# A change to a kernel

A Trainium2 kernel in raw Bass. Each change is traced through the code before it is run; then its result is given, and at the end why.

## The inputs

From the reference program:

~~~python
kernel_name = 'mk_adaln_d1_jaxref_r8_2b9be3'
~~~

The reference program's inputs, by name, type and shape:

~~~text
L0_attn_x: float32 [8, 512, 128]
L0_attn_Wq: float32 [128, 128]
L0_attn_bq: float32 [128]
L0_attn_Wk: float32 [128, 128]
L0_attn_bk: float32 [128]
L0_attn_Wv: float32 [128, 128]
L0_attn_bv: float32 [128]
L0_attn_Wp: float32 [128, 128]
L0_attn_bp: float32 [128]
L0_ffn_shared_gate: float32 [256, 128]
L0_ffn_shared_up: float32 [256, 128]
L0_ffn_shared_down: float32 [128, 256]
L0_ffn_gate_w: float32 [8, 128, 256]
L0_ffn_up_w: float32 [8, 128, 256]
L0_ffn_down_w: float32 [8, 256, 128]
L0_ffn_router_w: float32 [8, 128]
L0_ffn_routing_bias: float32 [8]
L0_c: float32 [8, 128]
L0_wmod: float32 [128, 768]
~~~

## The kernel

This version passes the check below. Parts that the changes do not touch are left out, as marked.

~~~python
from contextlib import ExitStack
import concourse.bass as bass
from concourse import mybir
ALU = mybir.AluOpType
ACT = mybir.ActivationFunctionType
AX_X = mybir.AxisListType.X
F32 = mybir.dt.float32
BF16 = mybir.dt.bfloat16
P = 128
B, T, C = 8, 512, 128
H = 16
DH = C // H
TT = T // P
HG = 4
# ... lines 15 to 19 left out
E, I = 8, 256
IC = I // P
# ... lines 22 to 28 left out
U32 = mybir.dt.uint32
I32 = mybir.dt.int32
TOKENS = B * T
K_TOP = 2
REC = C + 2
# ... lines 34 to 50 stand in the diff
    with ctx:
        def sb(name, shape, dt=F32):
            return ctx.enter_context(nc.sbuf_tensor(name, shape, dt))
# ... lines 54 to 57 left out
        st_bank = [psum(f"st{i}", [P, T]) for i in range(2)]
        mx_bank = [psum(f"mx{i}", [P, 2, T]) for i in range(2)]
        pv_bank = psum("pv", [P, T])
        misc = psum("misc", [P, T])
# ... lines 62 to 71 left out
        ident = sb("ident", [P, P])
# ... lines 73 to 99 left out
        h2T = sb("h2T", [P, B * T])
# ... lines 101 to 107 left out
        shared_w = sb("shared_w", [P, 4, P])
# ... lines 109 to 122 left out
        next_row = [sb(f"next_row{i}", [P, E]) for i in range(2)]
# ... lines 124 to 137 left out
        rec = [sb(f"rec{i}", [P, K_TOP, TT, REC]) for i in range(2)]
# ... lines 139 to 159 stand in the diff
        nat = x1_flat[:, 2 * DIRECT * T:2 * DIRECT * T + 6 * C].rearrange("p (j c) -> p j c", c=C)
        direct = [[x1_flat[:, (DIRECT * i + g) * T:(DIRECT * i + g + 1) * T] for g in range(DIRECT)] for i in range(2)]
        silu_s = pt[0][:, 0:IC, :]
# ... lines 163 to 180 stand in the diff
        routed_dram = nc.dram_tensor("routed", (E * REGION + P, REC), F32).ap()
        result_dram = nc.dram_tensor("results", (K_TOP * TOKENS, C), F32).ap()
# ... lines 183 to 216 left out
        rows_ready = sem("rows_ready")
# ... lines 218 to 221 left out
        routed_loaded = sem("routed_loaded")
# ... lines 223 to 225 left out
        misc_free = sem("misc_free")
# ... lines 227 to 242 left out
        s_silu = sem("s_silu")
        s_act = sem("s_act")
        s_down = sem("s_down")
        s_gated = sem("s_gated")
        s_out = sem("s_out")
        table_chain = sem("table_chain")
        early_ready = sem("early_ready")
        tables_ready = sem("tables_ready")
        padding_written = sem("padding_written")
        xu_loaded = [sem(f"xu_loaded{i}") for i in range(RING)]
        xuT_full = sem("xuT_full")
        xuT_ready = sem("xuT_ready")
        gu_full = sem("gu_full")
        silu_ready = sem("silu_ready")
        act_ready = sem("act_ready")
        w_ready = sem("w_ready")
        yu_full = sem("yu_full")
        yu_ready = sem("yu_ready")
        yu_sent = [sem(f"yu_sent{i}") for i in range(RING)]
        results_loaded = [sem(f"results_loaded{i}") for i in range(B)]
# ... lines 263 to 292 left out
            def plus(self, k):
                return Batch(self.const + k, self.it)
        def use(b, what):
            if b.const == -1:
                return BEFORE.index(what)
            if b.const == 0:
                return len(BEFORE) + FIRST.index(what)
            steady = len(BEFORE) + len(FIRST) + min(b.n - 1, B - 3) * len(STEADY)
            if b.const < B - 2:
                return steady + STEADY.index(what)
            if b.const == B - 2:
                return steady + NEXT_TO_LAST.index(what)
            return steady + len(NEXT_TO_LAST) + LAST.index(what)
# ... lines 306 to 310 left out
        AHEAD, B0, B1, B_LAST = Batch(-1), Batch(0), Batch(1), Batch(B - 1)
        def batches(body):
# ... lines 313 to 315 left out
            body(B_LAST, False, True)
        def wide(b, n):
            return b.const == B - 1 and n >= SLOTS // 2
        def score_bank(b, n, hh):
# ... lines 320 to 327 stand in the diff
        def direct_fill(f):
# ... lines 329 to 365 left out
        def load_ones(eng, i):
            eng.dma_start(ks[i][MROW:STACK].rearrange("p h (r c) -> p (h r) c", c=P),
                          ones_bf[MROW:STACK, :].unsqueeze(1).to_broadcast([M_PARTS, H * TT, P])).then_inc(key_ones[i], 16)
        def fill_values(eng, i):
            eng.memset(vs[i][:], 0.0).then_inc(v_cleared[i], 1)
            eng.wait_ge(v_cleared[i], 1)
            eng.memset(value_rows(i, 0)[:, :, :, DH], 1.0).then_inc(v_ready[i], 1)
            eng.memset(value_rows(i, 1)[:, :, :, DH], 1.0).then_inc(v_ready[i], 1)
        def hold(eng, sem_, value):
            eng.wait_ge(sem_, value)
            if eng.engine == nc.gpsimd.engine:
# ... lines 377 to 388 stand in the diff
            sp.dma_start(x_in[:], x[0].rearrange("(p t) c -> p t c", p=P)).then_inc(x_in_loaded, 16)
# ... lines 390 to 397 left out
            sp.dma_start(nat[:, 4:6, :], sh_down.rearrange("c (j i) -> c j i", j=IC)).then_inc(shared_loaded, 16)
# ... lines 399 to 493 left out
            sp.dma_start(weights[:, :, 0:I], gate_w.rearrange("e c i -> c e i")).then_inc(routed_loaded, 16)
            sp.dma_start(weights[:, :, I:2 * I], up_w.rearrange("e c i -> c e i")).then_inc(routed_loaded, 16)
            for j in range(IC):
# ... lines 497 to 524 stand in the diff
            sp.wait_ge(out_stored, 16 * B)
            sp.wait_ge(q_stored, all_stored(B_LAST, 0))
            sp.wait_ge(k_stored, all_stored(B_LAST, 1))
        @block.gpsimd
        def _(pool):
            pool.memset(ident[:], 0.0).then_inc(setup_pool, 1)
            pool.wait_ge(setup_pool, 1)
            pool.affine_select(out=ident[:], in_=ident[:], compare_op=ALU.not_equal, fill=1.0, base=0,
                               pattern=[[-1, P]], channel_multiplier=1).then_inc(consts_ready, 1)
# ... lines 534 to 545 left out
            pool.affine_select(out=earlier_token[:], in_=ones_bf[:], compare_op=ALU.is_gt, fill=0.0, base=0,
                               pattern=[[1, P]], channel_multiplier=-1).then_inc(consts_ready, 1)
# ... lines 548 to 553 left out
            for k in range(RING):
                pool.memset(digit[:, k:k + 1], float(E ** k)).then_inc(consts_ready, 1)
            pool.memset(pad_row[:], 0.0).then_inc(pad_ready, 1)
            pool.wait_ge(pad_ready, 1)
# ... lines 558 to 564 stand in the diff
            pool.iota(home[:], pattern=[[TOKENS, K_TOP], [1, TT]], base=0, channel_multiplier=TT,
                      allow_small_or_imprecise_dtypes=True).then_inc(setup_pool, 1)
            def residual(b):
                ga = mod_now[b.par][:, 0, :]
                pool.wait_ge(mod_loaded[b.par], 16 * (b.half + 1))
                pool.tensor_tensor(bp_ga[:], bp_bc[:], ga, ALU.mult).then_inc(bp_ga_ready, 1)
                pool.tensor_tensor(wp_ga[:], wT[:, 3, :], ga, ALU.mult).then_inc(wp_ga_ready, 1)
# ... lines 572 to 587 left out
            def scatter_rows(b, i):
                k, t = i // TT, i % TT
                pool.indirect_dma_start(out=routed_dram, out_offset=bass.IndirectOffsetOnAxis(ap=row_u[:, k, t:t + 1], axis=0),
                                        in_=rec[b.par][:, k, t, :], in_offset=None).then_inc(scattered, 16)
# ... lines 592 to 600 left out
            def scatter(b):
                hold(pool, rows_ready, b.n + 1)
                for i in range(K_TOP * TT):
                    scatter_rows(b, i)
# ... lines 605 to 629 left out
            scatter(B_LAST.plus(-1))
# ... lines 631 to 647 stand in the diff
            act.dma_start(router_nat[:], router_w).then_inc(c_loaded, 16)
# ... lines 649 to 654 left out
            act.activation(router_T[:], misc[:, B:B + E], ACT.Copy).then_inc(misc_free, 1)
# ... lines 656 to 659 left out
            def project_in(b, done):
                act.wait_ge(misc_full, done + 1)
                nb = b.n % B
                act.activation(hT[:], misc[:], ACT.Identity, bias=mod_T[:, 0, bass.ds(nb, 1)],
                               scale=mod_T[:, 1, bass.ds(nb, 1)]).then_inc(misc_free, 1)
# ... lines 665 to 757 left out
                        evacuate_qk(b.plus(2), 1, use(b, "k"))
# ... lines 759 to 798 stand in the diff
                for t in range(TT):
                    dve.bn_stats(st[:, t, :], src(t)).then_inc(chain, 1)
                for t in range(TT):
                    hold(dve, chain, TT * b.n + t + 1)
                    dve.bn_aggr(mv[:, t, :], st[:, t, :]).then_inc(ready, 1)
# ... lines 804 to 811 left out
            def clean_weights(i):
                pair, base = slice(i, i + 2), 5 * (i // 2)
# ... lines 814 to 829 left out
            def layer_norm2(b):
                normalise(x1_tile(b), mv2, rstd2, rstd2_ready, ln2, ln2_ready, b)
            def maxima(fills):
                for f in fills:
                    b, g, hh, half = fill_of(f)
# ... lines 835 to 880 left out
            def choose(b):
                step = 2 + 2 * TT
# ... lines 883 to 906 left out
            def gate_modulation(done):
# ... lines 908 to 911 left out
                dve.scalar_tensor_tensor(gate_rows, gate_rows, -1.0, gate_rows, ALU.mult, ALU.max).then_inc(gate_chain, 1)
# ... lines 913 to 915 left out
                dve.scalar_tensor_tensor(gate_rows, gate_sign, -1.0, gate_rows, ALU.add, ALU.mult).then_inc(gates_ready, 1)
            count = [0]
            def step(ins):
                count[0] += 1
# ... lines 920 to 977 stand in the diff
            clean_weights(2)
# ... lines 979 to 986 left out
            def body(b, first, last):
                for n in range(SLOTS):
# ... lines 989 to 1015 left out
                        add_router_bias(b.plus(-1), use(b, "lg"))
# ... lines 1017 to 1026 stand in the diff
                        assign_rows(b.plus(-1), use(b, "rank"))
            batches(body)
            def shared_act(b, j):
# ... lines 1030 to 1042 stand in the diff
            shared_act(0, 0)
            normalise_y(B_LAST, YG - 1, use(B_LAST, "y1_last"))
            shared_act(0, 1)
            shared_act(1, 0)
            residual_sum(B_LAST, use(B_LAST, "out_last"))
# ... lines 1048 to 1107 stand in the diff
                ins.then_inc(out_chain, 1)
                dve.wait_ge(out_chain, chained[0])
            def add_results(b):
                dve.wait_ge(results_loaded[b], 16 * K_TOP)
                linked(dve.tensor_tensor(results[b][0], results[b][0], results[b][1], ALU.add))
            def gate_and_add(b):
                r, xb = results[b][0], x1[:, TT * b:TT * (b + 1), :]
                linked(dve.tensor_tensor(r, r, gb_bc[:, b:b + 1, :].to_broadcast([P, TT, C]), ALU.mult))
                dve.tensor_tensor(xb, xb, r, ALU.add).then_inc(out_ready, 1)
            def finish_first(b):
                add_results(b)
                gate_and_add(b)
            def finish(b):
# ... lines 1121 to 1148 stand in the diff
            def transposes(src):
                for t in range(TT):
                    last = pe.transpose(misc[:, t * P:(t + 1) * P], src(t), ident[:])
                return last
            def free(done):
                pe.wait_ge(misc_free, done)
# ... lines 1155 to 1194 left out
            def h2_T(b, done):
                free(done)
                pe.wait_ge(h2_ready, K_TOP * b.n + 1)
                transposes(lambda t: rec[b.par][:, 0, t, 0:C]).then_inc(misc_full, 1)
            def router_logits(done):
                free(done)
                for t in range(TT):
                    last = pe.matmul(misc[:, t * E:(t + 1) * E], h2T_now[:, t * P:(t + 1) * P], router_T[:],
                                     start=True, stop=True)
                last.then_inc(misc_full, 1)
            def ranks(b, done):
                free(done)
                pe.wait_ge(marks_ready, b.n + 1)
                pe.matmul(misc[:, 0:(TT + 1) * E], earlier_token[:], marks[:].rearrange("p t e -> p (t e)"), start=True, stop=True)
                for t in range(TT):
                    last = pe.matmul(misc[:, (t + 1) * E:(TT + 1) * E], ones_bf[:],
                                     marks[:, t:t + 1, :].to_broadcast([P, TT - t, E]), start=False, stop=True,
                                     skip_group_check=True)
                last.then_inc(misc_full, 1)
# ... lines 1214 to 1336 left out
            def body(b, first, last):
                for n in range(SLOTS):
# ... lines 1339 to 1363 left out
                    if n == 15 and not first:
# ... lines 1365 to 1374 stand in the diff
                pe.wait_ge(s_act, IC * (b + 1))
                if b >= 2:
# ... lines 1377 to 1383 stand in the diff
            pe.wait_ge(exp_done, HG * SLOTS * B)
            shared_up(0, 0)
            y_T(B_LAST, YG - 1, use(B_LAST, "y1_last"))
            shared_up(0, 1)
            all_y_T(use(B_LAST, "yT_last"))
            shared_up(1, 0)
# ... lines 1390 to 1443 stand in the diff
        "L0_ffn_gate_w", "L0_ffn_up_w", "L0_ffn_down_w", "L0_ffn_router_w", "L0_ffn_routing_bias",
# ... lines 1445 to 1458 left out
~~~

## The check

Each version is built for the chip and then run in the instruction-level simulator with its race detector on. The run must end, and the outputs must be finite and agree with the reference within bounds. A version can fail by a data race, a semaphore race, a deadlock, NaN or inf, wrong values, a read of memory that it has not written, or a refusal by the build. The simulator fills memory that was never written with NaN and refuses most reads of bytes that still belong to an earlier tile.

## Change 1, to the kernel above

~~~diff
--- before.py
+++ after.py
@@ -34,17 +34,17 @@
 REGION = TOKENS + P
 DIRECT = 1
 DIRECT_FILLS = DIRECT * 2 * HG
-UNITS = K_TOP * TOKENS // P + E
 RING = 8
-MOST_UNITS = K_TOP * TOKENS // P + E - 1
 WRING = 6
-ARING = 4
+ARING = 3
 FAR = 1 << 20
-EARLY = 40
-LATE = UNITS - EARLY
-FIRST_SHARED = 2
-H2T_AT, LOGITS_AT, LIKELIEST_AT, CHOOSE_AT, RANK_AT, SCATTER_AT = 8, 10, 12, 14, 16, 16
-TABLES_AT = 18
+PAIR = 2 * P
+EARLY_PAIRS, LATE_PAIRS = 16, 12
+PAIRS = EARLY_PAIRS + LATE_PAIRS
+UNITS = PAIRS + K_TOP * TOKENS // P + E - 1 - 2 * PAIRS
+LAST_TABLE = (UNITS - PAIRS + RING - 1) // RING * RING + RING - LATE_PAIRS % RING
+TABLE = PAIRS + LAST_TABLE
+FIRST_SHARED = 3
 def adaln_block(nc: bass.Bass, x, Wq, bq, Wk, bk, Wv, bv, Wp, bp, sh_gate, sh_up, sh_down,
                 gate_w, up_w, down_w, router_w, routing_bias, c, wmod, out):
     ctx = ExitStack()
@@ -139,21 +139,22 @@
         x1 = sb("x1", [P, B * TT, C])
         pad_row = sb("pad_row", [P, REC])
         first_row = sb("first_row", [P, E])
-        unit_start = sb("unit_start", [P, UNITS])
+        unit_start = sb("unit_start", [P, 2 * EARLY_PAIRS])
         earlier = sb("earlier", [P, E, E])
         padded = sb("padded", [P, E])
         padded_i = sb("padded_i", [P, E], I32)
         region_end = sb("region_end", [P, E])
         skip = sb("skip", [P, E])
-        taken = sb("taken", [P, E])
-        entered = sb("entered", [P, UNITS, E])
-        skipped = sb("skipped", [P, UNITS, E])
-        unit_f = sb("unit_f", [P, 2, UNITS])
-        unit_row = sb("unit_row", [P, UNITS], I32)
+        taken = [sb(f"taken{i}", [P, E]) for i in range(2)]
+        blocks = sb("blocks", [P, E])
+        entered = sb("entered", [P, LAST_TABLE, E])
+        skipped = sb("skipped", [P, LAST_TABLE, E])
+        unit_f = sb("unit_f", [P, 2, TABLE])
+        unit_row = sb("unit_row", [P, TABLE], I32)
         digit = sb("digit", [P, RING])
-        digits = sb("digits", [P, UNITS // RING, RING])
-        packed_f = sb("packed_f", [P, UNITS // RING])
-        turn_experts = sb("turn_experts", [P, UNITS // RING], I32)
+        digits = sb("digits", [P, TABLE // RING, RING])
+        packed_f = sb("packed_f", [P, TABLE // RING])
+        turn_experts = sb("turn_experts", [P, TABLE // RING], I32)
         end_row = sb("end_row", [P, E], I32)
         bias_direct = sb("bias_direct", [P, DIRECT, 2])
         x1_flat = x1[:].rearrange("p r c -> p (r c)")
@@ -163,18 +164,18 @@
         act_s = pt[1][:].rearrange("p (b j) t -> p b j t", b=2)
         gated = pt[0][:, 2, :].rearrange("p (t c) -> p t c", t=TT)
         odd_q, odd_k = (b[1].rearrange("p h t -> p (h t)").bitcast(F32) for b in (qs, ks))
-        xu = [odd_k[:, i * REC:(i + 1) * REC] for i in range(RING)]
-        y_u = [odd_q[:, i * C:(i + 1) * C] for i in range(RING)]
-        w_u = [xu[i][:, C:C + 1] for i in range(RING)]
-        home_u = sb("home_u", [P, RING], U32)
+        xu = [odd_k[:, 2 * i * REC:2 * (i + 1) * REC].rearrange("p (h c) -> p h c", h=2) for i in range(RING)]
+        y_u = [odd_q[:, 2 * i * C:2 * (i + 1) * C].rearrange("p (h c) -> p h c", h=2) for i in range(RING)]
+        home_u = sb("home_u", [P, RING, 2], U32)
         unit_a = vs[0][:].rearrange("p t h d -> p (t h d)")
         unit_b = vs[1][:].rearrange("p t h d -> p (t h d)")
-        xuT = [unit_a[:, i * P:(i + 1) * P] for i in range(2)]
-        silu_u = [unit_a[:, 2 * P + i * I:2 * P + (i + 1) * I] for i in range(2)]
-        act_u = [unit_b[:, i * I:(i + 1) * I] for i in range(ARING)]
         flat_pt = [b[:].rearrange("p h t -> p (h t)") for b in pt]
-        w_unit = [b[:, o:o + 3 * I] for b, o in ((unit_a, 2 * P + 2 * I), (unit_b, ARING * I), (flat_pt[1], 0), (flat_pt[1], 3 * I),
+        wide_u = IC * PAIR
+        silu_u = [unit_a[:, i * wide_u:(i + 1) * wide_u] for i in range(2)]
+        act_u = [unit_b[:, 0:wide_u], unit_b[:, wide_u:2 * wide_u], flat_pt[1][:, 6 * I:6 * I + wide_u]]
+        w_unit = [b[:, o:o + 3 * I] for b, o in ((unit_a, 2 * wide_u), (unit_b, 2 * wide_u), (flat_pt[1], 0), (flat_pt[1], 3 * I),
                                                  (flat_pt[0], 0), (flat_pt[0], 3 * I))]
+        xuT = [b[:, 2 * wide_u + 3 * I:2 * wide_u + 3 * I + PAIR] for b in (unit_a, unit_b)]
         results = [[(odd_q, odd_k)[b // (B // 2)][:, (2 * (b % (B // 2)) + k) * T:(2 * (b % (B // 2)) + k + 1) * T]
                     .rearrange("p (t c) -> p t c", t=TT) for k in range(K_TOP)] for b in range(B)]
         q_dram = [nc.dram_tensor(f"q_parts{i}", (PARTS, DH, H, T), BF16).ap() for i in range(2)]
@@ -320,8 +321,25 @@
             if wide(b, n) and hh >= 2:
                 return mx_bank[1][:, hh % 2, :]
             return st_bank[hh % 2][:]
-        def y_bank(slot):
-            return (pv_bank[:], mx_bank[1][:, 1, :])[slot % 2][:, 0:C]
+        def halves(u):
+            return 2 if u < PAIRS else 1
+        def sends(slot, before):
+            return sum(halves(u) for u in range(slot, before, RING))
+        def xT_bank(u):
+            return pv_bank[:, 0:halves(u) * P]
+        def up_bank(u, which):
+            return mx_bank[u % 2][:, which, 0:halves(u) * I]
+        def y_bank(u):
+            return st_bank[u % 2][:, 0:halves(u) * C].rearrange("p (h c) -> p h c", h=halves(u))
+        def shared_bank(b, j, which):
+            if b < FIRST_SHARED:
+                return mx_bank[j][:, which, :]
+            turn = (IC * (b - FIRST_SHARED) + j) % 3
+            if turn == 0:
+                return (pv_bank, misc)[which][:]
+            return mx_bank[2 - turn][:, which, :]
+        def down_bank(b):
+            return st_bank[(b + 1) % 2]
         def fill_of(f):
             b, g = f // (2 * HG * G), f // (2 * HG) % G
             return Batch(b), g, f // 2 % HG, f % 2
@@ -377,12 +395,7 @@
                 eng.sem_inc(pool_held, 1)
         result_v = result_dram.rearrange("(k b p t) c -> p k b t c", k=K_TOP, b=B, p=P)
         out_v = out.rearrange("b (p t) c -> p b t c", p=P)
-        OUT_ORDER = (2, 0, 3, 1, 4, 5, 6, 7)
-        def load_results(eng, half):
-            for slot in range(RING):
-                eng.wait_ge(yu_sent[slot], 16 * len(range(slot, MOST_UNITS, RING)))
-            for b in OUT_ORDER:
-                eng.dma_start(results[b][half], result_v[:, half, b]).then_inc(results_loaded[b], 16)
+        OUT_ORDER = (3, 0, 4, 1, 5, 2, 6, 7)
         block = ctx.enter_context(nc.Block())
         @block.sync
         def _(sp):
@@ -497,28 +510,38 @@
                 sp.dma_start(weights[:, :, 2 * I + j * C:2 * I + (j + 1) * C], down_w[:, j * P:(j + 1) * P, :].rearrange("e i c -> i e c")).then_inc(routed_loaded, 16)
             sp.wait_ge(pad_ready, 2)
             sp.dma_start(routed_dram[E * REGION:E * REGION + P, :], pad_row[:]).then_inc(padding_written, 16)
-            def load_unit(u, slot, wait):
-                row = sp.value_load(unit_row[0:1, bass.ds(u, 1)], min_val=0, max_val=E * REGION)
-                if wait:
+            def load_unit(u):
+                slot, rows = u % RING, halves(u) * P
+                row = sp.value_load(unit_row[0:1, bass.ds(u, 1)], min_val=0, max_val=E * REGION + P - rows)
+                if u >= RING:
                     sp.wait_ge(yu_ready, u - RING + 1)
-                sp.dma_start(xu[slot], routed_dram[bass.ds(row, P), :]).then_inc(xu_loaded[slot], 16)
-            def pad_regions():
+                sp.dma_start(xu[slot][:, 0:halves(u), :], routed_dram[bass.ds(row, rows), :].rearrange("(h p) c -> p h c", p=P)
+                             ).then_inc(xu_loaded[slot], 16)
+            def pad_regions(experts):
                 sp.wait_ge(tables_ready, 1)
-                for e in range(E):
+                for e in experts:
                     row = sp.value_load(end_row[0:1, e:e + 1], min_val=e * REGION, max_val=e * REGION + TOKENS)
                     sp.dma_start(routed_dram[bass.ds(row, P), :], pad_row[:]).then_inc(padding_written, 16)
             sp.wait_ge(early_ready, 1)
             sp.wait_ge(rows_free, 2 + B - 2)
             sp.wait_ge(st_full, HG * SLOTS * B)
-            for u in range(MOST_UNITS):
-                if u == EARLY - RING:
-                    pad_regions()
-                if u == EARLY:
+            for u in range(UNITS):
+                if u == 13:
+                    pad_regions(range(0, E // 2))
+                if u == 14:
+                    pad_regions(range(E // 2, E))
+                if u == EARLY_PAIRS:
                     sp.wait_ge(padding_written, 16 * (E + 1))
                     sp.wait_ge(scattered, BATCH_ROWS * B)
                     sp.wait_ge(tables_ready, 2)
-                load_unit(u, u % RING, u >= RING)
-            load_results(sp, 0)
+                if u == PAIRS:
+                    sp.wait_ge(tables_ready, 3)
+                load_unit(u)
+            for slot in range(RING):
+                sp.wait_ge(yu_sent[slot], 16 * sends(slot, UNITS))
+            for b in OUT_ORDER:
+                for k in range(K_TOP):
+                    sp.dma_start(results[b][k], result_v[:, k, b]).then_inc(results_loaded[b], 16)
             for place, b in enumerate(OUT_ORDER):
                 sp.wait_ge(out_ready, place + 1)
                 sp.dma_start(out_v[:, b], x1[:, TT * b:TT * (b + 1), :]).then_inc(out_stored, 16)
@@ -558,7 +581,7 @@
             pool.memset(pad_row[:, C + 1:C + 2], float(FAR)).then_inc(pad_ready, 1)
             pool.iota(first_row[:], pattern=[[REGION, E]], base=0, channel_multiplier=0,
                       allow_small_or_imprecise_dtypes=True).then_inc(consts_ready, 1)
-            pool.iota(unit_start[:], pattern=[[P, UNITS]], base=0, channel_multiplier=0,
+            pool.iota(unit_start[:], pattern=[[P, 2 * EARLY_PAIRS]], base=0, channel_multiplier=0,
                       allow_small_or_imprecise_dtypes=True).then_inc(consts_ready, 1)
             pool.affine_select(out=earlier[:], in_=ones_bf[:, 0:E * E].rearrange("p (e f) -> p e f", e=E), compare_op=ALU.is_gt,
                                fill=0.0, base=0, pattern=[[1, E], [-1, E]], channel_multiplier=0).then_inc(consts_ready, 1)
@@ -631,17 +654,17 @@
             rstd(mv2, ve2, var2_ready, rstd2, rstd2_ready, stats2_ready, B_LAST)
             rows_scattered(B_LAST.plus(-1))
             modulate2(B_LAST)
-            def send_unit(u, slot):
+            def send_unit(u):
+                slot = u % RING
                 hold(pool, yu_ready, u + 1)
-                pool.indirect_dma_start(out=result_dram, out_offset=bass.IndirectOffsetOnAxis(ap=home_u[:, slot:slot + 1], axis=0),
-                                        in_=y_u[slot], in_offset=None, bounds_check=K_TOP * TOKENS - 1,
-                                        oob_is_err=False).then_inc(yu_sent[slot], 16)
-            for u in range(MOST_UNITS):
-                if u == SCATTER_AT:
-                    hold(pool, rows_ready, B)
-                if SCATTER_AT <= u < SCATTER_AT + K_TOP * TT:
-                    scatter_rows(B_LAST, u - SCATTER_AT)
-                send_unit(u, u % RING)
+                for h in range(halves(u)):
+                    pool.indirect_dma_start(out=result_dram, out_offset=bass.IndirectOffsetOnAxis(ap=home_u[:, slot, h:h + 1], axis=0),
+                                            in_=y_u[slot][:, h, :], in_offset=None, bounds_check=K_TOP * TOKENS - 1,
+                                            oob_is_err=False).then_inc(yu_sent[slot], 16)
+            for u in range(UNITS):
+                if u == 4:
+                    scatter(B_LAST)
+                send_unit(u)
         @block.scalar
         def _(act):
             act.dma_start(c_nat[:], c).then_inc(c_loaded, 16)
@@ -759,40 +782,47 @@
             batches(body)
             def shared_silu(b, j):
                 act.wait_ge(s_full, IC * b + j + 1)
-                act.activation(silu_s[:, j, :], mx_bank[j][:, 0, :], ACT.Silu).then_inc(s_silu, 1)
+                if b > FIRST_SHARED:
+                    act.wait_ge(s_act, IC * (b - 1) + j + 1)
+                act.activation(silu_s[:, j, :], shared_bank(b, j, 0), ACT.Silu).then_inc(s_silu, 1)
             evacuate_y(B_LAST, YG - 1)
             shared_silu(0, 0)
             shared_silu(0, 1)
             evacuate_yT(use(B_LAST, "yT_last"))
             shared_silu(1, 0)
             shared_silu(1, 1)
-            def unit_xT(u, slot):
+            shared_silu(2, 0)
+            shared_silu(2, 1)
+            def unit_xT(u):
                 act.wait_ge(xuT_full, u + 1)
-                act.activation(xuT[slot % 2], mx_bank[0][:, slot % 2, 0:P], ACT.Copy).then_inc(xuT_ready, 1)
-            def unit_silu(u, slot):
+                act.activation(xuT[u % 2][:, 0:halves(u) * P], xT_bank(u), ACT.Copy).then_inc(xuT_ready, 1)
+            def unit_silu(u):
                 act.wait_ge(gu_full, u + 1)
-                act.activation(silu_u[slot % 2], st_bank[slot % 2][:, 0:I], ACT.Silu).then_inc(silu_ready, 1)
-            def unit_y(u, slot):
+                act.activation(silu_u[u % 2][:, 0:halves(u) * I], up_bank(u, 0), ACT.Silu).then_inc(silu_ready, 1)
+            def unit_y(u):
                 act.wait_ge(yu_full, u + 1)
-                act.activation(y_u[slot], y_bank(slot), ACT.Copy, scale=w_u[slot]).then_inc(yu_ready, 1)
+                for h in range(halves(u)):
+                    last = act.activation(y_u[u % RING][:, h, :], y_bank(u)[:, h, :], ACT.Copy, scale=xu[u % RING][:, h, C:C + 1])
+                last.then_inc(yu_ready, 1)
             for u in range(2):
-                unit_xT(u, u)
-            for i in range(MOST_UNITS + 2):
-                if i < MOST_UNITS:
-                    unit_silu(i, i % RING)
-                if i + 2 < MOST_UNITS:
-                    unit_xT(i + 2, (i + 2) % RING)
+                unit_xT(u)
+            for i in range(UNITS + 2):
+                if i < UNITS:
+                    unit_silu(i)
+                if i + 2 < UNITS:
+                    unit_xT(i + 2)
+                if i == UNITS + 1:
+                    shared_silu(FIRST_SHARED, 0)
                 if i >= 2:
-                    unit_y(i - 2, (i - 2) % RING)
-                if i == H2T_AT:
+                    unit_y(i - 2)
+                if i == 1:
                     evacuate_h2T(B_LAST, use(B_LAST, "h2T_last"))
-                if i == LOGITS_AT + 1:
+                if i == 3:
                     exp_minus_logits(B_LAST, use(B_LAST, "lg_last"))
-            for b in range(FIRST_SHARED, B):
+            shared_silu(FIRST_SHARED, 1)
+            for b in range(FIRST_SHARED + 1, B):
                 for j in range(IC):
                     shared_silu(b, j)
-                if b == FIRST_SHARED:
-                    load_results(act, 1)
         @block.vector
         def _(dve):
             def stats(src, st, mv, chain, ready, b):
@@ -920,58 +950,82 @@
                 ins.then_inc(table_chain, 1)
                 dve.wait_ge(table_chain, count[0])
             shift_p = P.bit_length() - 1
-            def region_starts():
-                step(dve.tensor_scalar(padded_i[:], padded_i[:], shift_p, shift_p, ALU.logical_shift_right, ALU.logical_shift_left))
-                step(dve.tensor_copy(padded[:], padded_i[:]))
+            def whole_blocks(dst, src, size, extra):
+                shift = size.bit_length() - 1
+                step(dve.tensor_scalar(padded_i[:], src, extra, None, ALU.add))
+                step(dve.tensor_scalar(padded_i[:], padded_i[:], shift, shift, ALU.logical_shift_right, ALU.logical_shift_left))
+                step(dve.tensor_copy(dst, padded_i[:]))
+            def starts():
                 step(dve.tensor_tensor(entered[:, 0:E, :], earlier[:], padded[:].unsqueeze(1).to_broadcast([P, E, E]), ALU.mult))
                 step(dve.tensor_reduce(region_end[:], entered[:, 0:E, :], AX_X, ALU.add))
-            def entered_units(units):
+            def take(rows, into):
+                step(dve.tensor_scalar(into[:], region_end[:], -1.0, float(rows), ALU.mult, ALU.add))
+                step(dve.tensor_scalar(into[:], into[:], 0.0, None, ALU.max))
+                step(dve.tensor_tensor(into[:], into[:], padded[:], ALU.min))
+            def skips(base):
                 step(dve.tensor_tensor(region_end[:], region_end[:], padded[:], ALU.add))
                 step(dve.tensor_scalar(skip[:], padded[:], -1.0, float(REGION), ALU.mult, ALU.add))
+                if base is not None:
+                    step(dve.tensor_tensor(skip[:, 0:E - 1], skip[:, 0:E - 1], base[:, 1:E], ALU.add))
+                    step(dve.tensor_tensor(skip[:, 0:E - 1], skip[:, 0:E - 1], base[:, 0:E - 1], ALU.subtract))
                 step(dve.memset(skip[:, E - 1:E], float(FAR)))
-                step(dve.tensor_tensor(entered[:, 0:units, :], unit_start[:, 0:units].unsqueeze(2).to_broadcast([P, units, E]),
+            def places(first, units, every):
+                begin = unit_start[:, 0:units * every:every]
+                step(dve.tensor_tensor(entered[:, 0:units, :], begin.unsqueeze(2).to_broadcast([P, units, E]),
                                        region_end[:].unsqueeze(1).to_broadcast([P, units, E]), ALU.is_ge))
-            def unit_places(units):
                 step(dve.tensor_tensor(skipped[:, 0:units, :], entered[:, 0:units, :],
                                        skip[:].unsqueeze(1).to_broadcast([P, units, E]), ALU.mult))
-                step(dve.tensor_reduce(unit_f[:, 0, 0:units], skipped[:, 0:units, :], AX_X, ALU.add))
-                step(dve.tensor_reduce(unit_f[:, 1, 0:units], entered[:, 0:units, 0:E - 1], AX_X, ALU.add))
-                step(dve.tensor_tensor(unit_f[:, 0, 0:units], unit_f[:, 0, 0:units], unit_start[:, 0:units], ALU.add))
+                step(dve.tensor_reduce(unit_f[:, 0, first:first + units], skipped[:, 0:units, :], AX_X, ALU.add))
+                step(dve.tensor_reduce(unit_f[:, 1, first:first + units], entered[:, 0:units, 0:E - 1], AX_X, ALU.add))
+                step(dve.tensor_tensor(unit_f[:, 0, first:first + units], unit_f[:, 0, first:first + units], begin, ALU.add))
+            def rows_from(first, units, base, ready):
+                dve.tensor_scalar(unit_row[:, first:first + units], unit_f[:, 0, first:first + units], base, float(E * REGION),
+                                  ALU.add, ALU.min).then_inc(ready, 1)
             def unit_experts(first, units, ready):
                 turns = slice(first // RING, (first + units) // RING)
-                step(dve.tensor_tensor(digits[:, turns, :], unit_f[:, 1, 0:units].rearrange("p (g k) -> p g k", k=RING),
+                step(dve.tensor_tensor(digits[:, turns, :], unit_f[:, 1, first:first + units].rearrange("p (g k) -> p g k", k=RING),
                                        digit[:].unsqueeze(1).to_broadcast([P, units // RING, RING]), ALU.mult))
                 step(dve.tensor_reduce(packed_f[:, turns], digits[:, turns, :], AX_X, ALU.add))
                 dve.tensor_copy(turn_experts[:, turns], packed_f[:, turns]).then_inc(ready, 1)
-            def early_regions():
-                dve.wait_ge(misc_free, use(B_LAST.plus(-1), "rank") + 1)
-                step(dve.tensor_tensor(padded[:], next_row[B % 2][:], first_row[:], ALU.subtract))
-                step(dve.tensor_scalar(padded_i[:], padded[:], 0.0, None, ALU.add))
-                region_starts()
-                step(dve.tensor_scalar(taken[:], region_end[:], -1.0, float(EARLY * P), ALU.mult, ALU.add))
-                step(dve.tensor_scalar(taken[:], taken[:], 0.0, None, ALU.max))
-                step(dve.tensor_tensor(taken[:], taken[:], padded[:], ALU.min))
-            def early_units():
-                entered_units(EARLY)
-                unit_places(EARLY)
-                dve.tensor_scalar(unit_row[:, 0:EARLY], unit_f[:, 0, 0:EARLY], float(E * REGION), None, ALU.min).then_inc(early_ready, 1)
-                unit_experts(0, EARLY, early_ready)
-            def late_regions():
+            def early_tables(part):
+                if part == 0:
+                    dve.wait_ge(misc_free, use(B_LAST.plus(-1), "rank") + 1)
+                    step(dve.tensor_tensor(padded[:], next_row[B % 2][:], first_row[:], ALU.subtract))
+                    whole_blocks(padded[:], padded[:], PAIR, 0.0)
+                if part == 1:
+                    starts()
+                    take(EARLY_PAIRS * PAIR, taken[0])
+                if part == 2:
+                    skips(None)
+                    places(0, EARLY_PAIRS, 2)
+                if part == 3:
+                    rows_from(0, EARLY_PAIRS, 0.0, early_ready)
+                    unit_experts(0, EARLY_PAIRS, early_ready)
+            def late_tables(part):
                 used = next_row[B % 2]
-                dve.wait_ge(misc_free, use(B_LAST, "rank_last") + 1)
-                dve.tensor_copy(end_row[:], used[:]).then_inc(tables_ready, 1)
-                step(dve.tensor_tensor(padded[:], used[:], first_row[:], ALU.subtract))
-                step(dve.tensor_tensor(padded[:], padded[:], taken[:], ALU.subtract))
-                step(dve.tensor_scalar(padded_i[:], padded[:], float(P - 1), None, ALU.add))
-                region_starts()
-            def late_entered():
-                entered_units(LATE)
-                step(dve.tensor_tensor(skip[:, 0:E - 1], skip[:, 0:E - 1], taken[:, 1:E], ALU.add))
-                step(dve.tensor_tensor(skip[:, 0:E - 1], skip[:, 0:E - 1], taken[:, 0:E - 1], ALU.subtract))
-            def late_rows():
-                unit_places(LATE)
-                dve.tensor_scalar(unit_row[:, EARLY:UNITS], unit_f[:, 0, 0:LATE], taken[:, 0:1], float(E * REGION),
-                                  ALU.add, ALU.min).then_inc(tables_ready, 1)
+                if part == 0:
+                    dve.wait_ge(misc_free, use(B_LAST, "rank_last") + 1)
+                    dve.tensor_copy(end_row[:], used[:]).then_inc(tables_ready, 1)
+                    step(dve.tensor_tensor(blocks[:], used[:], first_row[:], ALU.subtract))
+                    step(dve.tensor_tensor(blocks[:], blocks[:], taken[0][:], ALU.subtract))
+                    whole_blocks(blocks[:], blocks[:], P, float(P - 1))
+                    whole_blocks(padded[:], blocks[:], PAIR, 0.0)
+                if part == 1:
+                    starts()
+                    take(LATE_PAIRS * PAIR, taken[1])
+                    skips(taken[0])
+                if part == 2:
+                    places(EARLY_PAIRS, LATE_PAIRS, 2)
+                    rows_from(EARLY_PAIRS, LATE_PAIRS, taken[0][:, 0:1], tables_ready)
+                if part == 3:
+                    step(dve.tensor_tensor(padded[:], blocks[:], taken[1][:], ALU.subtract))
+                    step(dve.tensor_tensor(taken[0][:], taken[0][:], taken[1][:], ALU.add))
+                    starts()
+                    skips(taken[0])
+                if part == 4:
+                    places(PAIRS, LAST_TABLE, 1)
+                    rows_from(PAIRS, LAST_TABLE, taken[0][:, 0:1], tables_ready)
+                    unit_experts(EARLY_PAIRS, TABLE - EARLY_PAIRS, tables_ready)
             stats1(B0)
             layer_norm1(B0)
             clean_weights(0)
@@ -1017,10 +1071,8 @@
                     if n in (13, 14) and not first:
                         (likeliest, choose)[n - 13](b.plus(-1))
                     maxima(fills[1])
-                    if n == 9 and last:
-                        early_regions()
-                    if n == 10 and last:
-                        early_units()
+                    if n in (8, 9, 10, 12) and last:
+                        early_tables((8, 9, 10, 12).index(n))
                     if n == 12 and not last:
                         split_max(b.plus(1), 0, use(b, "m0"))
                     if n == 15 and not first:
@@ -1030,13 +1082,13 @@
                 dve.wait_ge(s_silu, IC * b + j + 1)
                 if b >= 2:
                     dve.wait_ge(s_down, b - 1)
-                dve.tensor_tensor(act_s[:, b % 2, j, :], silu_s[:, j, :], mx_bank[j][:, 1, :], ALU.mult).then_inc(s_act, 1)
+                dve.tensor_tensor(act_s[:, b % 2, j, :], silu_s[:, j, :], shared_bank(b, j, 1), ALU.mult).then_inc(s_act, 1)
             def shared_sum(b):
                 dve.wait_ge(s_down, b + 1)
                 dve.wait_ge(gb_loaded, 16)
-                if b == 1:
+                if b >= 1:
                     dve.wait_ge(s_out, b)
-                dve.tensor_tensor(gated, st_bank[b % 2][:].rearrange("p (t c) -> p t c", t=TT),
+                dve.tensor_tensor(gated, down_bank(b)[:].rearrange("p (t c) -> p t c", t=TT),
                                   gb_bc[:, b:b + 1, :].to_broadcast([P, TT, C]), ALU.mult).then_inc(s_gated, 1)
                 dve.wait_ge(s_gated, b + 1)
                 dve.tensor_tensor(x1[:, TT * b:TT * (b + 1), :], x1[:, TT * b:TT * (b + 1), :], gated, ALU.add).then_inc(s_out, 1)
@@ -1048,60 +1100,58 @@
             stats2(B_LAST)
             shared_act(1, 1)
             shared_sum(0)
-            def unit_rows(u, slot, turn, wait):
-                dve.wait_ge(xu_loaded[slot], 16 * (turn + 1))
-                if wait:
-                    dve.wait_ge(yu_sent[slot], 16 * turn)
-                dve.tensor_copy(home_u[:, slot:slot + 1], xu[slot][:, C + 1:C + 2])
-            def unit_act(u, slot):
+            shared_act(2, 0)
+            def unit_rows(u):
+                slot = u % RING
+                dve.wait_ge(xu_loaded[slot], 16 * (u // RING + 1))
+                if u >= RING:
+                    dve.wait_ge(yu_sent[slot], 16 * sends(slot, u))
+                dve.tensor_copy(home_u[:, slot, 0:halves(u)], xu[slot][:, 0:halves(u), C + 1])
+            def unit_act(u):
                 dve.wait_ge(silu_ready, u + 1)
-                dve.tensor_tensor(act_u[slot % ARING], silu_u[slot % 2], st_bank[slot % 2][:, I:2 * I], ALU.mult).then_inc(act_ready, 1)
+                dve.tensor_tensor(act_u[u % ARING][:, 0:halves(u) * I], silu_u[u % 2][:, 0:halves(u) * I], up_bank(u, 1),
+                                  ALU.mult).then_inc(act_ready, 1)
             def experts_of(turn):
                 return dve.value_load(turn_experts[0:1, bass.ds(turn, 1)], min_val=0, max_val=E ** RING - 1)
-            def unit_weights(u, slot, experts, wait):
+            def unit_weights(u, experts):
+                slot = u % RING
                 shift = E.bit_length() - 1
                 first = dve.snap(dve.to_reg(((experts >> (shift * slot)) & (E - 1)) * (3 * I)), min_val=0, max_val=(E - 1) * 3 * I)
-                if wait:
+                if u >= WRING:
                     dve.wait_ge(yu_full, u - WRING + 1)
                 dve.tensor_copy(w_unit[u % WRING], weights.rearrange("p e i -> p (e i)")[:, bass.ds(first, 3 * I)]).then_inc(w_ready, 1)
             dve.wait_ge(routed_loaded, 64)
             dve.wait_ge(early_ready, 2)
-            experts = [experts_of(0)]
+            experts = experts_of(0)
             for u in range(2):
-                unit_weights(u, u, experts[0], False)
+                unit_weights(u, experts)
+            shared_act(2, 1)
             shared_sum(1)
+            layer_norm2(B_LAST)
             for u in range(2):
-                unit_rows(u, u, 0, False)
-            dve.wait_ge(s_down, FIRST_SHARED)
-            for i in range(MOST_UNITS):
+                unit_rows(u)
+            shared_sum(2)
+            for i in range(UNITS):
                 ahead = i + 2
-                if ahead < MOST_UNITS:
-                    if ahead == EARLY:
-                        dve.wait_ge(tables_ready, 3)
+                if ahead < UNITS:
+                    if ahead == EARLY_PAIRS:
+                        dve.wait_ge(tables_ready, 4)
                     if ahead % RING == 0:
-                        experts = [experts_of(ahead // RING)]
-                    unit_weights(ahead, ahead % RING, experts[0], ahead >= WRING)
-                unit_act(i, i % RING)
-                if ahead < MOST_UNITS:
-                    unit_rows(ahead, ahead % RING, ahead // RING, ahead >= RING)
-                if i == 0:
-                    layer_norm2(B_LAST)
-                if i == LOGITS_AT:
+                        experts = experts_of(ahead // RING)
+                    unit_weights(ahead, experts)
+                unit_act(i)
+                if ahead < UNITS:
+                    unit_rows(ahead)
+                if i == 2:
                     add_router_bias(B_LAST, use(B_LAST, "lg_last"))
-                if i == LIKELIEST_AT:
+                if i == 3:
                     likeliest(B_LAST)
-                if i == CHOOSE_AT:
+                if i == 4:
                     choose(B_LAST)
-                if i == RANK_AT:
+                if i == 6:
                     assign_rows(B_LAST, use(B_LAST, "rank_last"))
-                if i == TABLES_AT:
-                    late_regions()
-                if i == TABLES_AT + 2:
-                    late_entered()
-                if i == TABLES_AT + 4:
-                    late_rows()
-                if i == TABLES_AT + 6:
-                    unit_experts(EARLY, LATE, tables_ready)
+                if i in (7, 8, 9, 10, 11):
+                    late_tables(i - 7)
             chained = [0]
             def linked(ins):
                 chained[0] += 1
@@ -1121,28 +1171,26 @@
                 r = results[b][0]
                 add_results(b)
                 dve.wait_ge(s_down, b + 1)
-                dve.tensor_tensor(r, st_bank[b % 2][:].rearrange("p (t c) -> p t c", t=TT), r, ALU.add).then_inc(s_gated, 1)
+                dve.tensor_tensor(r, down_bank(b)[:].rearrange("p (t c) -> p t c", t=TT), r, ALU.add).then_inc(s_gated, 1)
                 dve.wait_ge(s_gated, b + 1)
                 gate_and_add(b)
-            shared_act(2, 0)
-            shared_act(2, 1)
-            shared_act(3, 0)
-            finish(2)
-            shared_act(3, 1)
-            shared_act(4, 0)
+            for j in range(IC):
+                shared_act(3, j)
+            for j in range(IC):
+                shared_act(4, j)
+            finish(3)
+            for j in range(IC):
+                shared_act(5, j)
             finish_first(0)
-            finish(3)
-            shared_act(4, 1)
-            shared_act(5, 0)
+            finish(4)
+            for j in range(IC):
+                shared_act(6, j)
             finish_first(1)
-            finish(4)
-            shared_act(5, 1)
-            shared_act(6, 0)
             finish(5)
-            shared_act(6, 1)
-            shared_act(7, 0)
+            for j in range(IC):
+                shared_act(7, j)
+            finish_first(2)
             finish(6)
-            shared_act(7, 1)
             finish(7)
         @block.tensor
         def _(pe):
@@ -1365,10 +1413,12 @@
                         ranks(b.plus(-1), use(b, "rank"))
             batches(body)
             def shared_up(b, j):
-                if b >= 1:
+                if 1 <= b < FIRST_SHARED:
                     pe.wait_ge(s_act, IC * (b - 1) + j + 1)
+                if b > FIRST_SHARED + 1 or b == FIRST_SHARED + 1 and j == 1:
+                    pe.wait_ge(s_act, IC * b + j - 2)
                 for which in range(2):
-                    last = pe.matmul(mx_bank[j][:, which, :], shared_w[:, IC * which + j, :], h2T[:, T * b:T * (b + 1)],
+                    last = pe.matmul(shared_bank(b, j, which), shared_w[:, IC * which + j, :], h2T[:, T * b:T * (b + 1)],
                                      start=True, stop=True)
                 last.then_inc(s_full, 1)
             def shared_dn(b):
@@ -1377,7 +1427,7 @@
                     pe.wait_ge(s_gated, b - 1)
                 for t in range(TT):
                     for j in range(IC):
-                        last = pe.matmul(st_bank[b % 2][:, t * P:(t + 1) * P], act_s[:, b % 2, j, t * P:(t + 1) * P],
+                        last = pe.matmul(down_bank(b)[:, t * P:(t + 1) * P], act_s[:, b % 2, j, t * P:(t + 1) * P],
                                          shared_down[:, j, :], start=(j == 0), stop=(j == IC - 1))
                 last.then_inc(s_down, 1)
             products(B_LAST, SLOTS - 1)
@@ -1390,54 +1440,68 @@
             project_out(B_LAST, use(B_LAST, "out_last"))
             shared_up(1, 1)
             shared_dn(0)
-            def unit_T(u, slot, turn):
-                pe.wait_ge(xu_loaded[slot], 16 * (turn + 1))
-                pe.transpose(mx_bank[0][:, slot % 2, 0:P], xu[slot][:, 0:C], ident[:]).then_inc(xuT_full, 1)
-            def unit_up(u, slot, wait):
+            def unit_T(u):
+                slot = u % RING
+                pe.wait_ge(xu_loaded[slot], 16 * (u // RING + 1))
+                if u >= 1:
+                    pe.wait_ge(xuT_ready, u)
+                for h in range(halves(u)):
+                    last = pe.transpose(xT_bank(u)[:, h * P:(h + 1) * P], xu[slot][:, h, 0:C], ident[:])
+                last.then_inc(xuT_full, 1)
+            def unit_up(u):
                 pe.wait_ge(xuT_ready, u + 1)
-                if wait:
+                if u >= 2:
                     pe.wait_ge(act_ready, u - 1)
                 else:
                     pe.wait_ge(w_ready, u + 1)
+                rows = halves(u) * P
                 for m in range(2 * IC):
-                    last = pe.matmul(st_bank[slot % 2][:, m * P:(m + 1) * P], w_unit[u % WRING][:, m * P:(m + 1) * P], xuT[slot % 2],
-                                     start=True, stop=True)
+                    last = pe.matmul(up_bank(u, m // IC)[:, m % IC * rows:(m % IC + 1) * rows], w_unit[u % WRING][:, m * P:(m + 1) * P],
+                                     xuT[u % 2][:, 0:rows], start=True, stop=True)
                 last.then_inc(gu_full, 1)
-            def unit_dn(u, slot, wait):
+            def unit_dn(u):
                 pe.wait_ge(act_ready, u + 1)
-                if wait:
+                if u >= 2:
                     pe.wait_ge(yu_ready, u - 1)
+                else:
+                    pe.wait_ge(s_gated, FIRST_SHARED - 1 + u)
+                for h in range(halves(u)):
+                    for j in range(IC):
+                        first = (j * halves(u) + h) * P
+                        last = pe.matmul(y_bank(u)[:, h, :], act_u[u % ARING][:, first:first + P],
+                                         w_unit[u % WRING][:, 2 * I + j * C:2 * I + (j + 1) * C], start=(j == 0), stop=(j == IC - 1))
+                last.then_inc(yu_full, 1)
+            shared_up(2, 0)
+            shared_up(2, 1)
+            shared_dn(1)
+            unit_T(0)
+            shared_dn(2)
+            unit_T(1)
+            pe.wait_ge(routed_loaded, 64)
+            for i in range(UNITS + 2):
+                if i < UNITS:
+                    unit_up(i)
+                if i + 2 < UNITS:
+                    unit_T(i + 2)
+                if i == UNITS + 1:
+                    pe.wait_ge(misc_free, use(B_LAST, "rank_last") + 1)
+                    shared_up(FIRST_SHARED, 0)
+                if i >= 2:
+                    unit_dn(i - 2)
+                if i == 1:
+                    h2_T(B_LAST, use(B_LAST, "h2T_last"))
+                if i == 2:
+                    router_logits(use(B_LAST, "lg_last"))
+                if i == 6:
+                    ranks(B_LAST, use(B_LAST, "rank_last"))
+            shared_up(FIRST_SHARED, 1)
+            for j in range(IC):
+                shared_up(FIRST_SHARED + 1, j)
+            shared_dn(FIRST_SHARED)
+            for b in range(FIRST_SHARED + 2, B):
                 for j in range(IC):
-                    last = pe.matmul(y_bank(slot), act_u[slot % ARING][:, j * P:(j + 1) * P],
-                                     w_unit[u % WRING][:, 2 * I + j * C:2 * I + (j + 1) * C], start=(j == 0), stop=(j == IC - 1))
-                last.then_inc(yu_full, 1)
-            pe.wait_ge(s_act, IC * (FIRST_SHARED - 1) + 1)
-            for u in range(2):
-                unit_T(u, u, 0)
-            shared_dn(1)
-            pe.wait_ge(routed_loaded, 64)
-            for i in range(MOST_UNITS + 2):
-                if i < 2:
-                    pe.wait_ge(s_gated, FIRST_SHARED - 1 + i)
-                if i < MOST_UNITS:
-                    unit_up(i, i % RING, i >= 2)
-                if i + 2 < MOST_UNITS:
-                    unit_T(i + 2, (i + 2) % RING, (i + 2) // RING)
-                if i >= 2:
-                    unit_dn(i - 2, (i - 2) % RING, i >= 4)
-                if i == H2T_AT:
-                    h2_T(B_LAST, use(B_LAST, "h2T_last"))
-                if i == LOGITS_AT:
-                    router_logits(use(B_LAST, "lg_last"))
-                if i == RANK_AT:
-                    ranks(B_LAST, use(B_LAST, "rank_last"))
-            shared_up(2, 0)
-            pe.wait_ge(yu_ready, MOST_UNITS)
-            shared_up(2, 1)
-            for b in range(FIRST_SHARED + 1, B):
-                shared_up(b, 0)
+                    shared_up(b, j)
                 shared_dn(b - 1)
-                shared_up(b, 1)
             shared_dn(B - 1)
 _INS = ["L0_attn_x", "L0_attn_Wq", "L0_attn_bq", "L0_attn_Wk", "L0_attn_bk", "L0_attn_Wv", "L0_attn_bv",
         "L0_attn_Wp", "L0_attn_bp", "L0_ffn_shared_gate", "L0_ffn_shared_up", "L0_ffn_shared_down",
~~~

### Trace

1. Hunks in order.
- Constants: `RING`=8, `ARING`=3, `PAIR`=256, `PAIRS`=28, `UNITS`=28+64+8-1-56=43, `LAST_TABLE`=(15+7)//8*8+8-4=20, `TABLE`=48, `FIRST_SHARED`=3.
- Tables resized; `taken` doubled; `blocks` is new.
- Aliases: `xu`, `y_u` hold two halves; `silu_u`, `act_u`, `w_unit`, `xuT` move inside `vs` and `pt`.
- Banks: `xT_bank`=`pv_bank`, `up_bank`=`mx_bank[u%2]`, `y_bank`=`st_bank[u%2]`, `shared_bank`, `down_bank`.
- `load_results` removed; new `OUT_ORDER`.
- SP: pair loads, padding at u=13/14, `tables_ready` 2 and 3, all result loads.
- Pool: iota of 32, two sends per pair, `scatter(B_LAST)` at u=4.
- ACT, DVE and PE: unit loops, table code and shared-expert order rewritten.

2. Space. `results` reaches 8*T=4096 floats in `odd_q`/`odd_k`; `xu` needs 16*130=2080, `y_u` 2048. `unit_a` needs 1024+768+256=2048 elements; the old need was 1024+768=1792. The shape of `vs` is left out. `flat_pt[1]` needs 1536+512=2048, which `act_s` (2×2×512) already spans. `mx_bank[..][:, which, 0:512]` is one bank, and the table tensors shrink.

3. Table sizes. `places(0,16,2)` and `places(28,20,1)` index `unit_start` below 32 and `entered` below 20. `unit_experts(16,32)` covers turns 2..5 and reads `unit_f[:,1,16:48]`, written by late parts 2 and 4. DVE reads turns up to 42//8=5. `tables_ready` gets part 0 (1), part 2 (2), and part 4 twice (3, 4), each separated by `step` waits, matching SP's 1, 2, 3 and DVE's 4 at ahead=16 (i=14, after i=11).

4. Coverage. Can units run short? Early takes 16 full pairs: seven batches give 7168 rows, at least 7168-8*255=5128 in whole pairs, above 4096. That leaves 4096 rows in at most 39 blocks, at least 32. Late pairs available: at least (32-8)/2=12, so 12 are taken. Singles: 39-24=15=`UNITS-PAIRS`. The count is exact.

5. SP load bounds. For a pair `max_val`=E*REGION+128-256; by step 4 a pair always starts on real rows. A late pair over a part-filled block reads pad rows, covered by `padding_written` 16*9 at u=16. Singles clamp to `E*REGION`, the pad block.

6. Deadlock around the scatter. Pool holds on `rows_ready` 8 before `send_unit(4)`. `choose` is at DVE i=4 and `assign_rows` at i=6, needing PE `ranks` at i=6, after `unit_T(8)`, which needs `xu_loaded[0]` 32, hence `yu_ready` 1 only. DVE `unit_rows(8)` at i=6 needs sends of unit 0, issued before the hold. SP `load_unit(12)` needs `yu_ready` 5, and `pad_regions` at 13 needs DVE i=7, whose `unit_rows(9)` needs unit 1 sent. No cycle forms.

7. `pv_bank`. `unit_T(u)` waits `xuT_ready` u, so the single bank alternates writer and reader. `unit_T(0)` follows `project_out(B_LAST)` and `shared_dn(1)`; earlier readers of `pv_bank` are in omitted lines. `shared_up(3,0)` writes `pv_bank` and `misc` at i=44, after `unit_up(42)` waited `xuT_ready` 43 and after the `misc_free` wait for "rank_last".

8. `xuT[u%2]` overwrite by ACT. `unit_xT(i+2)` follows `unit_silu(i)`, which waited `gu_full` i+1, so `unit_up(i)` has finished reading.

9. `mx_bank` handover into units. `unit_up(0)` writes `mx_bank[0]`, last read by `shared_act(2,0)`; `shared_dn(2)` waited `s_act` 6 earlier on PE, covering both banks. `unit_up(u≥2)` waits `act_ready` u-1. DVE issues `unit_weights(u)` before `unit_act(u-2)`; the two are ordered through the strict FIFO of the VectorE queue (the Trainium skill, "PSUM — Partial Sum Buffer").

10. `pt` aliases at the start. `w_unit[2]`=`flat_pt[1][0:768]` overlaps `act_s`. DVE writes it at i=0, after `shared_sum(2)` waited `s_down` 3, so `shared_dn(2)` has read. `act_u[2]` likewise. `w_unit[4]`, `[5]` overlap `silu_s` (0:1024) and `gated` (1024:1536), written at i=2, 3, after `unit_act` steps that follow DVE's own reads; `shared_sum(2)`'s final add reads `gated` two iterations before.

11. `act_u[u%3]`. `unit_act(u)` overwrites what `unit_dn(u-3)` read. PE iteration u-1 issues `unit_dn(u-3)` before iteration u's `unit_up(u)`; matmuls complete in order (the Trainium skill, "TensorE: Matmul & The Clock Gate"), and `gu_full` u+1 → `silu_ready` u+1 carries it.

12. `st_bank`. `down_bank(1)`=st0, `down_bank(2)`=st1. `unit_dn(0)` waits `s_gated` 2, `unit_dn(1)` waits 3: the readers are done. `shared_dn(0)` writes st1 now instead of st0, after `exp_done` full.

13. End of the units, `silu_s`. ACT at i=44 runs `shared_silu(3,0)`, writing `pt[0][0:512]`=`w_unit[4]`. Last users: 40%6=4 and 41%6=5, 42%6=0. ACT's `unit_y(40)` at i=42 and `unit_y(41)` at i=43 waited `yu_full` 41 and 42. `silu_s[:,1]` (512:1024) comes after `unit_y(42)`. Both writes are ordered after the readers.

14. End of the units, `act_s`. `shared_act(3,0)` writes `act_s[:,1,0]`=`flat_pt[1][1024:1536]`, within `w_unit[3]` (unit 39, long finished, ordered through ACT). `shared_act(3,1)` writes 1536:2048=`act_u[2]`, last unit 41; `s_silu` 8 follows `unit_y(42)`. `act_u[42%3=0]` lies in `unit_b`, untouched.

15. Shared banks at the end. (3,1) has turn 1, `mx_bank[1]`, last read by `unit_act(41)`; `unit_dn(41)` waited `act_ready` 42. (4,0) has turn 2, `mx_bank[0]`; `unit_dn(42)` waited 43. (4,1) has turn 0 and waits `s_act` 7 = (3,0) done. (5,0) waits 8, (5,1) 9, (7,1) 13: always three steps back. `shared_silu(4,j)` waits `s_act` 7+j before overwriting `silu_s`.

16. `shared_dn(3)` writes `down_bank(3)`=st0; is that still being read? `y_bank(42)`=st0, read by ACT `unit_y(42)`. The removed `pe.wait_ge(yu_ready, MOST_UNITS)` guarded this kind of reuse. `shared_dn(3)` waits `s_act` 8 = `shared_act(3,1)`, which waits `s_silu` 8, issued on ACT after `unit_y(42)` in its FIFO. The order holds through that chain. `shared_dn(4)` on st1 follows `unit_y(41)` likewise.

17. `s_gated` and `s_down`. `shared_dn(5)` on st0 waits `s_gated` 4 = `finish(3)`. PE order: up4, dn3, up5, dn4, up6, dn5, up7, dn6, dn7. DVE `shared_act(5,j)` needs `s_down` 4 (dn3); `finish(4)` needs dn4, needing `s_act` 10; up(7,1) needs (6,0), issued before `finish(5)`. DVE's finish order 3,0,4,1,5,2,6,7 equals `OUT_ORDER`.

18. `yu_sent`. `unit_rows(u)` waits 16*`sends(slot,u)`, the total issued so far, since the sends of u need `yu_ready` u+1, later. The wait is for the full count. `unit_y(u)` overwrites `y_u[slot]` after `yu_full` u+1 ← `act_ready` u+1, which follows `unit_rows(u)` on DVE. `load_unit(u)` overwriting `xu` follows `yu_ready` u-7, after all its readers. Result loads wait on every send.

19. `rec`. `layer_norm2(B_LAST)` moves earlier on DVE, after `shared_sum(1)`; PE's `shared_dn(1)` and `unit_T(0)` need nothing from it, and `h2_T` at i=1 waits `h2_ready`.

20. No fault certain on any schedule turned up. The riskiest new access is `shared_dn(3)` writing st0 while `unit_y(42)` reads it, closed by `pe.wait_ge(s_act, IC * (b + 1))` through `shared_silu(3,1)` placed after the last `unit_y`. The residual risk is a data race in the aliasing or in omitted lines. The version should pass.

Verdict before the run: it passes the check (chance of passing: 66 in 100).

### Result

The version passed the check. It also gave the right result on a Trainium2 chip.

## Why change 1 passed

A near version failed with a data race:

~~~text
PsumBankConflict: PSUM bank conflict (core 0): Activation READ(pv) and the earlier PE WRITE(pv) both use PSUM bank 6, partitions 0-31, and nothing orders them: the earlier instruction is PE instruction #1926 and engine Activation is only synchronized with PE instructions through #1924.
Prior Instruction I-9542 :  PE Matmult out=[dt.float32@pv_set+384:[[512, 128], [1, 128]]] in=[dt.float32@ident_set:[[128, 128], [1, 128]], dt.float32@ks1_set+390:[[4096, 128], [1, 128]]] start_tensor_calc=True stop_tensor_calc=True is_transpose=True tile_size=(128, 128) tile_position=(0, 0)  update:S[xuT_full]++1
[cut]
~~~

From that version to this one:

~~~diff
--- before.py
+++ after.py
@@ -327,5 +327,5 @@
             return sum(halves(u) for u in range(slot, before, RING))
         def xT_bank(u):
-            return pv_bank[:, u % 2 * PAIR:u % 2 * PAIR + halves(u) * P]
+            return pv_bank[:, 0:halves(u) * P]
         def up_bank(u, which):
             return mx_bank[u % 2][:, which, 0:halves(u) * I]
@@ -1444,4 +1444,6 @@
                 slot = u % RING
                 pe.wait_ge(xu_loaded[slot], 16 * (u // RING + 1))
+                if u >= 1:
+                    pe.wait_ge(xuT_ready, u)
                 for h in range(halves(u)):
                     last = pe.transpose(xT_bank(u)[:, h * P:(h + 1) * P], xu[slot][:, h, 0:C], ident[:])
@@ -1473,7 +1475,7 @@
             shared_up(2, 1)
             shared_dn(1)
-            for u in range(2):
-                unit_T(u)
+            unit_T(0)
             shared_dn(2)
+            unit_T(1)
             pe.wait_ge(routed_loaded, 64)
             for i in range(UNITS + 2):
~~~

The riskiest new use is the transpose target `xT_bank`, which puts every unit in the single bank `pv_bank`, written by PE in `unit_T` and read by ACT in `unit_xT`. The rule comes from the Trainium skill, "PSUM — Partial Sum Buffer": two engines on one bank and quadrant collide even at different columns, so the guard goes by bank.

The near version split `pv` into halves at `u % 2 * PAIR` with no wait, and issued `unit_T(0)` and `unit_T(1)` back to back. The prior instruction writes `pv_set+384` (256+128, odd half, h=1) from `ks1_set+390` (260+130, slot 1, h=1), likely `unit_T(1)`. ACT is synchronized only through #1924, two instructions before #1926, so the reader is likely `unit_xT(0)`, which waits `xuT_full` 1.

Here `pe.wait_ge(xuT_ready, u)` holds `unit_T(u)` until `unit_xT(u-1)` has finished reading, and `act.wait_ge(xuT_full, u + 1)` holds each read until its transposes complete. Writer and reader alternate on the bank.

The old kernel alternated over `mx_bank[0][:, slot % 2, 0:P]`, two 512-float rows and so two banks. The near version on a chip: not run.

The trace in hindsight. The forecast was right. Step 7 decided it: it quotes the `xuT_ready` u wait, the line whose absence gave the bank conflict in the near version. Step 4 is false in "seven batches give 7168 rows": `early_tables` runs at n = 8 to 12 of the last batch, before `assign_rows(b.plus(-1), use(b, "rank"))` at n = 15 adds batch 6, so six batches give 6144 rows; 6144-8*255=4104 still covers 4096. Step 2 gives the old need of `unit_b` (1792) as that of `unit_a`, which was 256+512+768=1536. Step 10 is off by one: only `w_unit[5]` overlaps `gated`, and it is written at i=3, three iterations after `shared_sum(2)`. Step 2 rested on the left-out shape of `vs`, and steps 7 and 12 on left-out earlier readers of `pv_bank` and `st_bank`. Steps 9 and 10 rested on queue order alone for same-engine accesses. The pass settles the space and these races for the checker; the chip run gave right values.

To carry over. When a double-buffered PSUM target moves from two banks into one, check that the next PE write waits for the previous ACT or DVE read to complete: separate column halves of one bank do not count as separate buffers.
